# Early diagonal add and record scatter ahead of the sparse/dense branch, with separate row buffers for the last two layer-0 tiles

A Trainium2 kernel in raw Bass, reviewed for correctness before it was run.

## The reference

~~~python
import numpy as np
import jax
import jax.numpy as jnp
def _softmax(x, axis=-1):
    return jax.nn.softmax(x, axis=axis)
def _gelu(x):
    return jax.nn.gelu(x, approximate=True)
def _silu(x):
    return jax.nn.silu(x)
def _sigmoid(x):
    return jax.nn.sigmoid(x)
def _layernorm(x, axis=-1, eps=1e-5):
    m = jnp.mean(x, axis=axis, keepdims=True)
    v = jnp.var(x, axis=axis, keepdims=True)
    return (x - m) / jnp.sqrt(v + eps)
def _scatter_add(tgt, idx, src, axis=0):
    return tgt.at[idx].add(src)
def _segment_sum(src, seg, n):
    return jax.ops.segment_sum(src, seg, n)
kernel_name = 'mk_adj_resnorm_d2_adj_128_313080'
def setup_inputs(seed: int = 0):
    np.random.seed(seed)
    _w = jnp.asarray
    def _rec_inputs():
        import jax
        import jax.numpy as jnp
        _gk = jax.random.key(seed)
        x = -0.000929 + 1 * jax.random.normal(jax.random.fold_in(_gk, 1), (8192, 128), jnp.float32)
        _a = jax.random.bernoulli(jax.random.fold_in(_gk, 2), 0.000488281, (8192, 8192))
        _a = jnp.logical_or(_a, jnp.swapaxes(_a, -1, -2))
        _a = jnp.logical_or(_a, jnp.eye(8192, dtype=bool))
        _af = _a.astype(jnp.float32)
        _af = _af * jax.random.uniform(jax.random.fold_in(_gk, 3), (8192, 8192), jnp.float32, 0.05, 0.0598829)
        adj = _af
        return x, adj
    x, adj = _rec_inputs()
    def _L0_gnn_setup():
        import jax, jax.numpy as jnp
        import numpy as np
        V0, V1, C = (64, 128, 128)
        V = V0 * V1
        key = jax.random.key(seed)
        ks = jax.random.split(key, 8)
        x = jax.random.normal(ks[0], (V, C), dtype=jnp.float32)
        edge_index = jax.random.randint(ks[1], (2, 100), 0, V)
        L = jnp.zeros((2, 2), dtype=jnp.float32)
        mass = jax.random.uniform(ks[2], (V,), dtype=jnp.float32) + 0.5
        evals0 = jax.random.uniform(ks[3], (V0,), dtype=jnp.float32) * 2.0
        evals1 = jax.random.uniform(ks[4], (V1,), dtype=jnp.float32) * 2.0
        evecs = jax.random.normal(ks[5], (V, V), dtype=jnp.float32) / np.float32(np.sqrt(V))
        diffusion_time = jax.random.uniform(ks[6], (2, C), dtype=jnp.float32)
        return {'x': x, 'edge_index': edge_index, 'L': L, 'mass': mass, 'evals0': evals0, 'evals1': evals1, 'evecs': evecs, 'diffusion_time': diffusion_time}
    _L0_gnn_all = _L0_gnn_setup()
    _L0_gnn_in = {k: v for k, v in _L0_gnn_all.items() if k in ('edge_index', 'L', 'mass', 'evals0', 'evals1', 'diffusion_time', )}
    del _L0_gnn_all
    def _L1_gnn_setup():
        import jax, jax.numpy as jnp
        import numpy as np
        N, IN, H, C = (4096, 128, 4, 32)
        HC = H * C
        EDGE_P = 0.008
        def _linear_params(key, fan_in, fan_out, bias=True):
            k1, k2 = jax.random.split(key)
            lim = 1.0 / np.sqrt(fan_in)
            W = jax.random.uniform(k1, (fan_in, fan_out), jnp.float32, -lim, lim)
            if not bias:
                return W
            b = jax.random.uniform(k2, (fan_out,), jnp.float32, -lim, lim)
            return (W, b)
        def _transformer_conv(x, adj, Wq, bq, Wk, bk, Wv, bv, Ws, bs, Wb):
            n = x.shape[0]
            q = (x @ Wq + bq).reshape(n, H, C)
            k = (x @ Wk + bk).reshape(n, H, C)
            v = (x @ Wv + bv).reshape(n, H, C)
            attn = jnp.einsum('nhc,mhc->hnm', q, k) / np.float32(np.sqrt(C))
            mask = adj == 0.0
            neg = jnp.where(mask[None], -jnp.inf, attn)
            m = jnp.max(neg, axis=-1, keepdims=True)
            all_inf = jnp.isneginf(m)
            e = jnp.where(mask[None], 0.0, jnp.exp(neg - jnp.where(all_inf, 0.0, m)))
            denom = jnp.sum(e, axis=-1, keepdims=True)
            alpha = e / jnp.where(denom == 0.0, 1.0, denom)
            out = jnp.einsum('hnm,mhc->hnc', alpha, v)
            out = jnp.transpose(out, (1, 2, 0)).reshape(n, C * H)
            x_r = x @ Ws + bs
            beta = jax.nn.sigmoid(jnp.concatenate([out, x_r, out - x_r], axis=-1) @ Wb)
            return beta * x_r + (1.0 - beta) * out
        key = jax.random.key(seed)
        ks = jax.random.split(key, 7)
        x = jax.random.normal(ks[0], (N, IN), jnp.float32)
        adj = (jax.random.uniform(ks[1], (N, N)) < EDGE_P).astype(jnp.float32)
        Wq, bq = _linear_params(ks[2], IN, HC)
        Wk, bk = _linear_params(ks[3], IN, HC)
        Wv, bv = _linear_params(ks[4], IN, HC)
        Ws, bs = _linear_params(ks[5], IN, HC)
        Wb = _linear_params(ks[6], 3 * HC, 1, bias=False)
        return dict(x=x, adj=adj, Wq=Wq, bq=bq, Wk=Wk, bk=bk, Wv=Wv, bv=bv, Ws=Ws, bs=bs, Wb=Wb)
    _L1_gnn_all = _L1_gnn_setup()
    _L1_gnn_in = {k: v for k, v in _L1_gnn_all.items() if k in ('Wq', 'bq', 'Wk', 'bk', 'Wv', 'bv', 'Ws', 'bs', 'Wb', )}
    del _L1_gnn_all
    return {
        "x": x,
        "adj": adj,
        "L0_gnn_edge_index": _L0_gnn_in["edge_index"],
        "L0_gnn_L": _L0_gnn_in["L"],
        "L0_gnn_mass": _L0_gnn_in["mass"],
        "L0_gnn_evals0": _L0_gnn_in["evals0"],
        "L0_gnn_evals1": _L0_gnn_in["evals1"],
        "L0_gnn_diffusion_time": _L0_gnn_in["diffusion_time"],
        "L1_gnn_Wq": _L1_gnn_in["Wq"],
        "L1_gnn_bq": _L1_gnn_in["bq"],
        "L1_gnn_Wk": _L1_gnn_in["Wk"],
        "L1_gnn_bk": _L1_gnn_in["bk"],
        "L1_gnn_Wv": _L1_gnn_in["Wv"],
        "L1_gnn_bv": _L1_gnn_in["bv"],
        "L1_gnn_Ws": _L1_gnn_in["Ws"],
        "L1_gnn_bs": _L1_gnn_in["bs"],
        "L1_gnn_Wb": _L1_gnn_in["Wb"],
    }
def reference(x, adj, L0_gnn_edge_index, L0_gnn_L, L0_gnn_mass, L0_gnn_evals0, L0_gnn_evals1, L0_gnn_diffusion_time, L1_gnn_Wq, L1_gnn_bq, L1_gnn_Wk, L1_gnn_bk, L1_gnn_Wv, L1_gnn_bv, L1_gnn_Ws, L1_gnn_bs, L1_gnn_Wb):
    import jax
    import jax.numpy as jnp
    def _L0_gnn_ref(x, edge_index, L, mass, evals0, evals1, evecs, diffusion_time):
        import jax, jax.numpy as jnp
        import numpy as np
        V0, V1, C = (64, 128, 128)
        V = V0 * V1
        x_spec = evecs.T @ (x * mass[:, None])
        e0 = jnp.exp(-evals0[:, None] * diffusion_time[0][None, :])
        e1 = jnp.exp(-evals1[:, None] * diffusion_time[1][None, :])
        diffusion_coefs = (e0[:, None, :] * e1[None, :, :]).reshape(V0 * V1, C)
        x_diffuse = evecs @ (diffusion_coefs * x_spec)
        return x_diffuse
    def _L1_gnn_ref(x, adj, Wq, bq, Wk, bk, Wv, bv, Ws, bs, Wb):
        import jax, jax.numpy as jnp
        import numpy as np
        N, IN, H, C = (4096, 128, 4, 32)
        HC = H * C
        EDGE_P = 0.008
        def _linear_params(key, fan_in, fan_out, bias=True):
            k1, k2 = jax.random.split(key)
            lim = 1.0 / np.sqrt(fan_in)
            W = jax.random.uniform(k1, (fan_in, fan_out), jnp.float32, -lim, lim)
            if not bias:
                return W
            b = jax.random.uniform(k2, (fan_out,), jnp.float32, -lim, lim)
            return (W, b)
        def _transformer_conv(x, adj, Wq, bq, Wk, bk, Wv, bv, Ws, bs, Wb):
            n = x.shape[0]
            q = (x @ Wq + bq).reshape(n, H, C)
            k = (x @ Wk + bk).reshape(n, H, C)
            v = (x @ Wv + bv).reshape(n, H, C)
            attn = jnp.einsum('nhc,mhc->hnm', q, k) / np.float32(np.sqrt(C))
            mask = adj == 0.0
            neg = jnp.where(mask[None], -jnp.inf, attn)
            m = jnp.max(neg, axis=-1, keepdims=True)
            all_inf = jnp.isneginf(m)
            e = jnp.where(mask[None], 0.0, jnp.exp(neg - jnp.where(all_inf, 0.0, m)))
            denom = jnp.sum(e, axis=-1, keepdims=True)
            alpha = e / jnp.where(denom == 0.0, 1.0, denom)
            out = jnp.einsum('hnm,mhc->hnc', alpha, v)
            out = jnp.transpose(out, (1, 2, 0)).reshape(n, C * H)
            x_r = x @ Ws + bs
            beta = jax.nn.sigmoid(jnp.concatenate([out, x_r, out - x_r], axis=-1) @ Wb)
            return beta * x_r + (1.0 - beta) * out
        return _transformer_conv(x, adj, Wq, bq, Wk, bk, Wv, bv, Ws, bs, Wb)
    x = _layernorm(x + _L0_gnn_ref(x, L0_gnn_edge_index, L0_gnn_L, L0_gnn_mass, L0_gnn_evals0, L0_gnn_evals1, adj, L0_gnn_diffusion_time), axis=-1)
    x = _layernorm(x + _L1_gnn_ref(x, adj, L1_gnn_Wq, L1_gnn_bq, L1_gnn_Wk, L1_gnn_bk, L1_gnn_Wv, L1_gnn_bv, L1_gnn_Ws, L1_gnn_bs, L1_gnn_Wb), axis=-1)
    return x
_drawn_inputs = setup_inputs
def setup_inputs(seed=0):
    import zlib
    import numpy as np
    out = dict(_drawn_inputs(seed))
    spreads = {'L0_gnn_L': (0.0, 0.1)}
    factors = {'L0_gnn_mass': 200.0,
     'L0_gnn_evals0': 200.0,
     'L0_gnn_evals1': 200.0,
     'L0_gnn_diffusion_time': 200.0,
     'L1_gnn_bq': 8.0,
     'L1_gnn_bk': 200.0}
    for name, (base, spread) in spreads.items():
        noise = np.random.default_rng([zlib.crc32(name.encode()), seed]).standard_normal(out[name].shape)
        drawn = base * np.exp(spread * noise) if base else spread * noise
        out[name] = jnp.asarray(drawn.astype(out[name].dtype))
    for name, factor in factors.items():
        out[name] = (out[name] * factor).astype(out[name].dtype)
    return out
~~~

## The kernel before

This version passed the check below.

Parts that the change does not touch are left out, as marked.

~~~python
from contextlib import ExitStack
import numpy as np
import concourse.bass as bass
from concourse import mybir
F32 = mybir.dt.float32
BF16 = mybir.dt.bfloat16
U32 = mybir.dt.uint32
I32 = mybir.dt.int32
ALU = mybir.AluOpType
ACT = mybir.ActivationFunctionType
AX_X = mybir.AxisListType.X
P = 128
N = 8192
C = 128
T = N // P
V0, V1 = 64, 128
H, HC = 4, 32
BANK = 512
HALF = N // 2
NBUF = 4
EPS = 1e-5
SCALE = float(1.0 / np.sqrt(np.float32(HC)))
FAR = 1e30
CREDIT = 1
SEG = 1024
SEGS = HALF // SEG
NCAND = N // SEG * 8
SLOTS = [k - 1 for k, tiles in ((29, 1), (16, 1), (15, 1), (14, 2), (13, 4), (12, 4), (11, 7), (10, 8), (9, 9), (8, 9),
                            (7, 8), (6, 5), (5, 3), (4, 2)) for _ in range(tiles)]
assert len(SLOTS) == T and SLOTS == sorted(SLOTS, reverse=True)
FEWEST, NCLS = 4, 16
MOST = FEWEST + NCLS - 1
ROW = 260
YW = C + 1
AT_COL, AT_VAL, AT_ID = C, C + NCAND, C + 2 * NCAND
WIDE0 = [sum(SLOTS[:j]) + j for j in range(T + 1)]
RING = 3
WAYS_SLOTS = {ways: [sum(SLOTS[j % ways:j + 1:ways]) for j in range(T)] for ways in (2, RING)}
def runs(key):
# ... lines 40 to 45 left out
    return out
def for_tiles(eng, body, ways, step=None, per=None, after=None):
    if ways == 2:
        parts = runs(lambda j: (SLOTS[j], SLOTS[min(j + 2, T - 1)], j >= T - 2, j < 4))
# ... lines 50 to 66 left out
class Steps:
    def __init__(self, eng, sem, carrier=None):
        self.eng, self.sem, self.base, self.turn, self.k, self.carrier = eng, sem, 0, None, 0, carrier
    def __call__(self, ins, carry=False):
# ... lines 71 to 90 left out
def build_program(nc, x, adj, mass, evals0, evals1, diff_time, Wq, bq, bq_row, Wk, bk, bk_row, Wv, bv, Ws, bs, Wb, out):
    with ExitStack() as ctx:
        def sb(name, shape, dt=F32):
            return ctx.enter_context(nc.sbuf_tensor(name, shape, dt))
        def sem(name):
            return ctx.enter_context(nc.semaphore(name))
        keep = nc.dram_tensor("kept_rows", [N, 2 * C], F32, kind="Internal").ap()
        records = nc.dram_tensor("records", [N, ROW], F32, kind="Internal").ap()
        y_table = nc.dram_tensor("y_table", [N, YW], F32, kind="Internal").ap()
        kv_table = nc.dram_tensor("kv_table", [N, 2 * C], F32, kind="Internal").ap()
        xsq_rows = nc.dram_tensor("xsq_rows", [N, 3 * C], F32, kind="Internal").ap()
        REC = T * ROW
# ... lines 103 to 112 left out
        free_at = [0]
        def carve(words):
            free_at[0] += words
            return arena[:, free_at[0] - words:free_at[0]]
        KMAX = SLOTS[0]
        drawn_y = [carve(SLOTS[b] * YW) for b in range(2)]
        match = carve(KMAX * NCAND)
        assert free_at[0] <= N
        free_at[0] = adj0
        y_prod = [carve(SLOTS[b] * C) for b in range(2)]
        assert free_at[0] <= adj0 + N
        free_at[0] = 0
        drawn_kv = [carve((SLOTS[b] + 1) * 2 * C) for b in range(RING)]
        qk_prod = carve((KMAX + 1) * C)
        ev_prod = [carve((SLOTS[b] + 1) * C) for b in range(RING)]
        summed = carve(N).rearrange("p (t c) -> p t c", c=C)
        free_at[0] = max(free_at[0], adj0 + N)
        cols_all = carve(WIDE0[T]).bitcast(U32)
        lower_all = carve(WIDE0[T])
        xsqkv = [carve(5 * C) for b in range(2)]
        rows_in = [carve(4 * C) for b in range(RING)]
        att = carve(C)
        logits = carve((KMAX + 1) * H)
        assert free_at[0] <= 3 * N + REC
        ident = sb("ident", [P, P])
        mass_sb = sb("mass_sb", [P, T])
        time_col = sb("time_col", [P, 2])
        neg_time = sb("neg_time", [P, 2])
        ev0 = sb("ev0", [P, V0])
        ev1 = sb("ev1", [P, V1])
        decay0 = sb("decay0", [P, V0])
        decay1 = sb("decay1", [P, V1])
        W_all = sb("W_all", [P, 4 * C])
        b_all = sb("b_all", [P, 4 * C])
        bq_col = sb("bq_col", [P, 1])
        bk_col = sb("bk_col", [P, 1])
# ... lines 149 to 209 left out
        NHOT = NCLS * T
# ... lines 211 to 214 left out
        bank = [ctx.enter_context(nc.psum_tensor(f"bank{b}", [P, BANK], F32)) for b in range(8)]
# ... lines 216 to 257 left out
        N_CONST = 14
        N_READY = 2 * SEGS + 6 + 2 * NCLS
# ... lines 260 to 296 left out
        diag_loaded = sem("diag_loaded")
        own_added = sem("own_added")
        xsq_back = [sem(f"xsq_back{b}") for b in range(RING)]
        own_back = [sem(f"own_back{b}") for b in range(RING)]
        cols_back = [sem(f"cols_back{b}") for b in range(RING)]
        drawn2 = [sem(f"drawn2{b}") for b in range(RING)]
        drawn2_used = sem("drawn2_used")
        arg_ready = sem("arg_ready")
        e_ready = sem("e_ready")
        z_ready = sem("z_ready")
        aggregated = sem("aggregated")
        ez_ready = sem("ez_ready")
        blended = sem("blended")
        scale_step = sem("scale_step")
        power_ready = sem("power_ready")
        final_ready = sem("final_ready")
        final_stored = sem("final_stored")
        def dense_sync(sp):
            sp.wait_ge(adj_summed, 2 * T)
            with sp.Fori(0, T) as t:
                for half in range(2):
                    sp.wait_ge(turned_psum[1], (t * 8 + 4 * half - 4 if half else t * 8) + CREDIT)
                    sp.dma_start(adj_buf[half], adj[bass.ds(t * P, P), half * HALF:(half + 1) * HALF])\
                      .then_inc(block_landed[half], 16)
                sp.wait_ge(x1_ready, t + CREDIT)
                sp.dma_start(x_tile[:], x[bass.ds(t * P, P), :]).then_inc(x_landed, 16)
                sp.wait_ge(kept_ready, t + 1 + CREDIT)
                sp.dma_start(keep[bass.ds(t * P, P), :], kept[:]).then_inc(kept_stored, 16)
            sp.wait_ge(kept_stored, 16 * T + CREDIT)
            with sp.Fori(0, T) as t:
                sp.wait_ge(s_masked[0], t * (H * 8) + CREDIT)
                sp.wait_ge(s_masked[1], t * (H * 8) + CREDIT)
                for half in range(2):
                    sp.dma_start(adj_buf[half], adj[bass.ds(t * P, P), half * HALF:(half + 1) * HALF])\
                      .then_inc(block_landed[half], 16)
                sp.wait_ge(res_ready, t + CREDIT)
                sp.dma_start(kept_in[:], keep[bass.ds(t * P, P), :]).then_inc(kept_back, 16)
                sp.wait_ge(res_ready, t + 1 + CREDIT)
                sp.dma_start(out[bass.ds(t * P, P), :], res[:]).then_inc(res_stored, 16)
            sp.wait_ge(res_stored, 16 * T + CREDIT)
        def dense_pool(pool):
            with pool.Fori(0, T) as t:
                pool.wait_ge(var_ready, t + 1)
                pool.tensor_tensor(rstd[:], moments[:, 1:2], minus_half[:, 0:1], ALU.pow).then_inc(rstd_ready, 1)
            with pool.Fori(0, T) as t:
                pool.wait_ge(var2_ready, t + 1)
                pool.tensor_tensor(rstd[:], moments[:, 1:2], minus_half[:, 0:1], ALU.pow).then_inc(rstd2_ready, 1)
        def dense_scalar(act):
            with act.Fori(0, T) as t:
# ... lines 346 to 362 left out
        def dense_tensor(pe):
            with pe.Fori(0, T) as t:
# ... lines 365 to 385 left out
                pe.wait_ge(kept_ready, t + CREDIT)
                pe.transpose(bank[4][:, 0:P], kept[:, 0:C], ident[:]).then_inc(x1T_psum, 1)
                pe.wait_ge(x1T_ready, t + 1)
                pe.matmul(bank[5][:, 0:P], W_all[:, C:2 * C], x1T[:], start=True, stop=True)
# ... lines 390 to 394 left out
            with pe.Fori(0, T) as t:
                pe.wait_ge(q_ready, t + 1)
                for h in range(H):
# ... lines 398 to 411 left out
                    for j in range(16):
                        pe.wait_ge(p_sbuf[j % 2], u * 8 + j // 2 + CREDIT)
                        for i in range(4):
                            k = 4 * j + i
                            tp = pe.transpose(bank[j % 2][:, i * P:(i + 1) * P], scores[:, k * P:(k + 1) * P],
                                              ident[:])
                        tp.then_inc(p_psum[j % 2], 1)
                        if j == 1:
                            pe.wait_ge(head_used, u + CREDIT)
                        if j:
                            add_values(j - 1)
                    add_values(15)
        def dense_vector(dve, step):
            def normalise(src, dst, asked, given, count):
                step(dve.reduce_sum(moments[:, 0:1], src, AX_X))
                step(dve.tensor_scalar(moments[:, 0:1], moments[:, 0:1], 1.0 / C, None, ALU.mult))
                step(dve.tensor_scalar(centred[:], src, moments[:, 0:1], None, ALU.subtract))
                step(dve.scalar_tensor_tensor(out=squares[:], in0=centred[:], scalar=1.0, in1=centred[:],
                                              op0=ALU.mult, op1=ALU.mult, accum_out=moments[:, 1:2]))
                dve.tensor_scalar(moments[:, 1:2], moments[:, 1:2], 1.0 / C, EPS, ALU.mult, ALU.add).then_inc(asked, 1)
                dve.wait_ge(given, count)
                return dve.tensor_scalar(dst, centred[:], rstd[:], None, ALU.mult)
            with dve.Fori(0, T) as t:
                step.enter(t, 5)
                for j in range(8):
                    dve.wait_ge(turned_psum[0], t * 8 + (j + 1) + CREDIT)
                    dve.wait_ge(turned_used[0], t * 8 + j + CREDIT)
                    dve.tensor_copy(turned[0], bank[0][:]).then_inc(turned_sbuf[0], 1)
                dve.wait_ge(turned_used[1], t * 8 + 8 + CREDIT)
                dve.wait_ge(x_landed, t * 16 + 16)
                step(dve.tensor_tensor(pre[:], bank[2][:, 0:C], x_tile[:], ALU.add))
                dve.wait_ge(kept_stored, t * 16 + CREDIT)
                normalise(pre[:], kept[:, 0:C], var_ready, rstd_ready, t + 1).then_inc(x1_ready, 1)
                dve.wait_ge(proj_ready, t + 1)
                dve.tensor_scalar(qT[:, bass.ds(t * P, P)], bank[5][:, 0:P], bq_col[:], None, ALU.add)
                dve.tensor_scalar(kT[:, bass.ds(t * P, P)], bank[5][:, P:2 * P], bk_col[:], None, ALU.add)
                dve.tensor_tensor(v_rows[:, t, :], bank[5][:, 2 * P:3 * P], b_all[:, 3 * C:], ALU.add)
                dve.tensor_tensor(kept[:, C:], bank[5][:, 3 * P:], b_all[:, 0:C], ALU.add).then_inc(kept_ready, 1)
                step.leave(T)
            for h in range(H):
                last = dve.memset(qz[:, h, :], 0.0)
            step(last)
            with dve.Fori(0, T) as t:
# ... lines 455 to 463 left out
                for h in range(H):
# ... lines 465 to 467 left out
                    for j in range(16):
                        dve.wait_ge(s_psum[j % 2], u * 8 + (j // 2 + 1))
                        dve.scalar_tensor_tensor(
                            out=scores[:, j * BANK:(j + 1) * BANK], in0=bank[6 + j % 2][:], scalar=SCALE,
                            in1=adj_buf[j // 8][:, (j % 8) * BANK:(j % 8 + 1) * BANK],
                            op0=ALU.mult, op1=ALU.add).then_inc(s_masked[j % 2], 1)
                    dve.wait_ge(s_masked[0], u * 8 + 8 + CREDIT)
                    dve.wait_ge(s_masked[1], u * 8 + 8 + CREDIT)
# ... lines 476 to 489 left out
                    dve.tensor_scalar(cat[:, 0:C].rearrange("p (c h) -> p h c", h=H)[:, h, :], bank[2][:, 0:HC],
                                      inv[:, h:h + 1], None, ALU.mult).then_inc(head_used, 1)
                dve.wait_ge(head_used, t * H + H + CREDIT)
                dve.wait_ge(kept_back, t * 16 + 16)
                dve.tensor_copy(cat[:, C:2 * C], kept_in[:, C:])
                step(dve.tensor_tensor(cat[:, 2 * C:], cat[:, 0:C], kept_in[:, C:], ALU.subtract))
                step(dve.tensor_tensor(prod[:], cat[:], Wb_rows[:], ALU.mult))
                dve.reduce_sum(beta[:, 0:1], prod[:], AX_X).then_inc(logit_ready, 1)
                dve.wait_ge(beta_ready, t + 1)
                step(dve.tensor_scalar(beta[:, 2:3], beta[:, 1:2], 1.0, None, ALU.add))
                step(dve.reciprocal(beta[:, 3:4], beta[:, 2:3]))
                step(dve.scalar_tensor_tensor(out=prod[:, 0:C], in0=cat[:, 2 * C:], scalar=beta[:, 3:4],
                                              in1=cat[:, 0:C], op0=ALU.mult, op1=ALU.subtract))
                step(dve.tensor_tensor(pre[:], kept_in[:, 0:C], prod[:, 0:C], ALU.subtract))
                dve.wait_ge(res_stored, t * 16 + CREDIT)
                normalise(pre[:], res[:], var2_ready, rstd2_ready, t + 1).then_inc(res_ready, 1)
                step.leave(T)
        def at(first, turn, ways=2):
            return first + ways * turn
        def stored(first, turn, ways=2):
            return 16 * (first // ways) + 16 * turn
        def gathered(first, turn, ways):
            return 16 * SLOTS[first] * turn + 16 * WAYS_SLOTS[ways][first]
        def own_and_slots(first, turn, ways):
            return bass.ds(WIDE0[first] + ways * (SLOTS[first] + 1) * turn, SLOTS[first] + 1)
        def slots_of(first, turn, ways):
            return bass.ds(WIDE0[first] + 1 + ways * (SLOTS[first] + 1) * turn, SLOTS[first])
        def carry(eng, carrier, turn):
            if not isinstance(turn, int):
                eng.sem_inc(carrier, 1)
        def closed(tiles):
            return tiles - 3
        def sparse_sync(sp):
            sp.wait_ge(sorted_out, 16 * T)
            with sp.Fori(0, T) as t:
                sp.dma_start(rec[:, t, :], records[bass.ds(t * P, P), :]).then_inc(record_back, 16)
                sp.wait_ge(record_back, t * 16 + 16)
                carry(sp, carried_sp, t)
# ... lines 528 to 534 left out
            def load(first, turn):
                if first >= RING:
                    load_cols(first, turn)
                b, t = first % RING, at(first, turn, RING)
                sp.dma_start(drawn_kv[b][:, 0:2 * C], kv_table[bass.ds(t * P, P), :]).then_inc(own_back[b], 16)
            sp.wait_ge(drawn_used, RING)
            for first in range(RING):
                load_cols(first, 0)
            for p in range(2):
                sp.wait_ge(xsq_stored[p], 16 * (T // 2))
                sp.wait_ge(kv_stored[p], 16 * (T // 2))
            for_tiles(sp, load, RING)
            sp.wait_ge(final_stored, 16 * T)
        def gather(pool, table, cols, s, to, done):
            pool.indirect_dma_start(out=to, out_offset=None, in_=table,
                                    in_offset=bass.IndirectOffsetOnAxis(ap=cols[:, s:s + 1], axis=0)).then_inc(done, 16)
        def scatter(pool, table, ids, of, done):
            pool.indirect_dma_start(out=table, out_offset=bass.IndirectOffsetOnAxis(ap=ids, axis=0), in_=of,
                                    in_offset=None).then_inc(done, 16)
        def sparse_pool(pool):
            pool.wait_ge(rank_ready, 1)
            for t in range(T):
                pool.wait_ge(own_added, t + 1)
                scatter(pool, records, rank_u[:, t:t + 1], rec[:, t, :], sorted_out)
            pool.wait_ge(y_stored, 16 * 4)
            def draw(first, turn):
                p = first % 2
                pool.wait_ge(draw_ready, at(first, turn) + 1)
                if first >= 2:
                    pool.wait_ge(drawn_used, at(first, turn) - 1)
                carry(pool, carried_pool, turn)
                for s in range(SLOTS[first]):
                    gather(pool, y_table, draw_cols[p], s, drawn_y[p][:, s * YW:(s + 1) * YW], drawn[p])
            for_tiles(pool, draw, 2)
            for p in range(2):
                pool.wait_ge(kv_stored[p], 16 * (T // 2))
            def draw2(first, turn):
                b = first % RING
# ... lines 573 to 580 left out
            def power(now):
# ... lines 582 to 587 left out
                pool.wait_ge(scale_step, n - 1)
                pool.tensor_tensor(shifted, mean_var_all[:, last:now, 0], inv_root, ALU.mult).then_inc(scale_step, 1)
                pool.wait_ge(scale_step, n)
                pool.tensor_scalar(shifted, shifted, -1.0, None, ALU.mult).then_inc(power_ready, 1)
                batches.append(now)
            def close_batch(tiles):
# ... lines 594 to 597 left out
                    power(closed(tiles))
            for_tiles(pool, draw2, RING, after=close_batch)
            pool.wait_ge(final_ready, len(batches) - 1)
            store_out(batches[-2], batches[-1])
            power(T)
            pool.wait_ge(final_ready, len(batches) - 1)
            store_out(batches[-2], batches[-1])
        def sparse_scalar(act):
            def store_xsq(first, turn):
                p, t = first % 2, at(first, turn)
                act.wait_ge(lin_used, t + 1)
                rows = bass.ds(t * P, P)
                act.dma_start(kv_table[rows, :], xsqkv[p][:, 3 * C:]).then_inc(kv_stored[p], 16)
                act.dma_start(xsq_rows[rows, :], xsqkv[p][:, 0:3 * C]).then_inc(xsq_stored[p], 16)
            def layer0(first, turn):
                t = at(first, turn)
                act.wait_ge(mean_ready, t + 1)
                act.activation(root[:], mom[:, 1:2], ACT.Sqrt, bias=eps_col[:]).then_inc(root_ready, 1)
                act.wait_ge(rowT_psum, t + 1)
                act.activation(x1T[:], bank[4][:, 0:P], ACT.Copy).then_inc(rowT_ready, 1)
                if first >= 1:
                    store_xsq(first - 1, turn)
            for_tiles(act, layer0, 2)
            store_xsq(T - 1, 0)
            def exp_z(first, turn):
                act.wait_ge(z_ready, at(first, turn, RING) + 1)
                act.activation(small[:, 20:21], small[:, 16:17], ACT.Exp, scale=-1.0).then_inc(ez_ready, 1)
            def load_rows(first, turn):
                b, t = first % RING, at(first, turn, RING)
                act.dma_start(rows_in[b][:, C:], xsq_rows[bass.ds(t * P, P), :]).then_inc(xsq_back[b], 16)
            def layer1(first, turn):
                if first >= 1:
# ... lines 630 to 635 left out
            for p in range(2):
                act.wait_ge(xsq_stored[p], 16 * (T // 2))
            load_rows(0, 0)
            batches = [0]
# ... lines 640 to 650 left out
        def sparse_tensor(pe):
            def layer0(first, turn):
                p, t = first % 2, at(first, turn)
                pe.wait_ge(drawn_used, t + 1)
                for s in range(SLOTS[first]):
                    pe.matmul(bank[p][:, 0:C], ident[:], y_prod[p][:, s * C:(s + 1) * C], start=s == 0, stop=False)
                pe.matmul(bank[p][:, 0:C], ident[:], rec[:, t, 0:C], start=False, stop=True).then_inc(pre_ready, 1)
                if first >= 1:
                    linear(first - 1, turn)
            def linear(first, turn):
                p, t = first % 2, at(first, turn)
                pe.wait_ge(row_ready, t + 1)
                pe.transpose(bank[4][:, 0:P], xsqkv[p][:, 2 * C:3 * C], ident[:]).then_inc(rowT_psum, 1)
                pe.wait_ge(rowT_ready, t + 1)
                pe.matmul(bank[6 + p][:], x1T[:], W_all[:], start=True, stop=True).then_inc(lin_ready, 1)
            for_tiles(pe, layer0, 2)
            linear(T - 1, 0)
            def layer1(first, turn):
                b = first % RING
                pe.wait_ge(drawn2_used, at(first, turn, RING) + 1)
                for s in range(SLOTS[first] + 1):
                    mm = pe.matmul(bank[b][:, 0:C], ident[:], ev_prod[b][:, s * C:(s + 1) * C], start=s == 0,
                                   stop=s == SLOTS[first])
                mm.then_inc(att_ready, 1)
            for_tiles(pe, layer1, RING)
        def sparse_vector(dve):
            step = Steps(dve, fast_step, carried)
            def wide(ap, n):
                return ap.unsqueeze(2).to_broadcast([P, ap.shape[1], n])
            def over(ap, n):
                return ap.unsqueeze(1).to_broadcast([P, n, ap.shape[1]])
            def choose(first, turn):
# ... lines 683 to 700 left out
            def look_up(first, turn):
# ... lines 702 to 707 left out
                step(dve.tensor_tensor(same, same, over(rec[:, t, AT_VAL:AT_VAL + NCAND], K), ALU.mult))
                dve.tensor_reduce(weight[p][:, 0:K], same, AX_X, ALU.add)
            def weigh_y(first, turn):
                p, t, K = first % 2, at(first, turn), SLOTS[first]
                dve.wait_ge(drawn[p], gathered(first, turn, 2))
                rows = drawn_y[p][:, 0:K * YW].rearrange("p (s w) -> p s w", w=YW)
                dve.tensor_copy(cols_all[:, slots_of(first, turn, 2)], rows[:, :, C])
                dve.tensor_tensor(y_prod[p][:, 0:K * C].rearrange("p (s c) -> p s c", c=C), rows[:, :, 0:C],
                                  wide(weight[p][:, 0:K], C), ALU.mult).then_inc(drawn_used, 1)
            def measure(first, turn):
                dve.wait_ge(pre_ready, at(first, turn) + 1)
                carry(dve, carried, turn)
                step(dve.bn_stats(stats[:], bank[first % 2][:, 0:C]), True)
                dve.bn_aggr(mom[:], stats[:]).then_inc(mean_ready, 1)
            def take_lin(first, turn):
                p, t = first % 2, at(first, turn)
                dve.wait_ge(lin_ready, t + 1)
                if first >= 2:
                    dve.wait_ge(kv_stored[p], stored(first, turn))
                dve.tensor_tensor(xsqkv[p].rearrange("p (a c) -> p a c", c=C)[:, 0:2, :],
                                  bank[6 + p][:, 0:2 * C].rearrange("p (a c) -> p a c", c=C),
                                  b_all[:, 0:2 * C].rearrange("p (a c) -> p a c", c=C), ALU.add)
                dve.tensor_tensor(xsqkv[p][:, 3 * C:], bank[6 + p][:, 2 * C:], b_all[:, 2 * C:], ALU.add)\
                   .then_inc(lin_used, 1)
            def normalise_x1(first, turn):
                p, t = first % 2, at(first, turn)
                dve.wait_ge(root_ready, t + 1)
                if first >= 2:
                    dve.wait_ge(xsq_stored[p], stored(first, turn))
                step(dve.reciprocal(rstd[:], root[:]))
                dve.tensor_scalar(xsqkv[p][:, 2 * C:3 * C], bank[p][:, 0:C], mom[:, 0:1], rstd[:], ALU.subtract, ALU.mult)\
                   .then_inc(row_ready, 1)
            def layer0(first, turn):
                weigh_y(first, turn)
                if first >= 1:
                    measure(first - 1, turn)
                if first + 2 < T:
                    choose(first + 2, turn)
                if first >= 1:
                    normalise_x1(first - 1, turn)
                if first >= 2:
                    take_lin(first - 2, turn)
                if first + 2 < T:
                    look_up(first + 2, turn)
            for t in range(T):
                dve.scalar_tensor_tensor(out=rec[:, t, 0:C], in0=y_rows[:, t, 0:C], scalar=diag[:, t:t + 1],
                                         in1=rec[:, t, 0:C], op0=ALU.mult, op1=ALU.add).then_inc(own_added, 1)
            dve.wait_ge(y_stored, 16 * 4)
            dve.wait_ge(own_added, T)
            step(dve.memset(lower_all, 0.0))
            for t in range(2):
                choose(t, 0)
                look_up(t, 0)
            for_tiles(dve, layer0, 2, step, lambda first: 5 + 2 * -(-SLOTS[first + 2] // 8))
            measure(T - 1, 0)
            normalise_x1(T - 1, 0)
            take_lin(T - 2, 0)
            take_lin(T - 1, 0)
            def layer1(first, turn):
# ... lines 767 to 802 left out
                step.need(most)
                dve.tensor_tensor(lg3, lg3, over(small[:, 0:H], K), ALU.subtract).then_inc(arg_ready, 1)
                if gated:
                    step.need(less)
# ... lines 807 to 811 left out
                dve.tensor_tensor(
                    ev_prod[b][:, 0:K * C].rearrange("p (s h c) -> p s h c", h=H, c=HC),
                    kv[:, :, C:].rearrange("p s (h c) -> p s h c", c=HC),
                    lg3.unsqueeze(3).to_broadcast([P, K, H, HC]), ALU.mult).then_inc(drawn2_used, 1)
                total = step.mark(dve.tensor_reduce(small[:, 4:8], lgT, AX_X, ALU.add))
                if blended_now:
# ... lines 818 to 838 left out
            def sum_z(first):
                dve.scalar_tensor_tensor(out=cat[:], in0=rows_in[first % RING][:, 0:3 * C], scalar=1.0, in1=Wb_rows[:],
                                         op0=ALU.mult, op1=ALU.mult, accum_out=small[:, 16:17]).then_inc(z_ready, 1)
            def mix(first):
                rows = rows_in[first % RING]
# ... lines 844 to 878 left out
        def _(sp):
            def load_block(h, g, b):
                rows = bass.ds((g * NBUF + b) * P, P)
                sp.dma_start(adj_buf[b], adj[rows, h * HALF:(h + 1) * HALF]).then_inc(adj_landed[b], 16)
            load_block(0, 0, 0)
            x_tiles = x.rearrange("(t p) c -> p t c", p=P)
            sp.dma_start(mass_sb[:], mass).then_inc(x_loaded, 16)
            sp.dma_start(rec[:, 0:NBUF, 0:C], x_tiles[:, 0:NBUF, :]).then_inc(x_loaded, 16)
            for b in (1, 2):
                load_block(0, 0, b)
# ... lines 889 to 897 left out
            ):
                sp.dma_start(to, of).then_inc(loaded, 16)
            sp.dma_start(rec[:, NBUF:, 0:C], x_tiles[:, NBUF:, :]).then_inc(x_rest_loaded, 16)
            for b in range(3, NBUF):
                load_block(0, 0, b)
            sp.dma_start(diag[:], adj.rearrange("a b -> (a b)")[0:N * N:N + 1].rearrange("(t p) -> p t", p=P),
                         allow_slow_non_contiguous=True).then_inc(diag_loaded, 16)
            for h in range(2):
                with sp.Fori(1 - h, T // NBUF) as g:
                    for b in range(NBUF):
# ... lines 908 to 911 left out
                        load_block(h, g, b)
            sp.wait_ge(y_copied[0], 8)
            sp.wait_ge(y_copied[1], 8)
            sp.wait_ge(rank_ready, 1)
            for part in range(4):
                tiles = slice(part * T // 4, (part + 1) * T // 4)
                sp.dma_start(y_table[part * N // 4:(part + 1) * N // 4, :].rearrange("(t p) c -> p t c", p=P),
                             y_rows[:, tiles, :]).then_inc(y_stored, 16)
            sp.wait_ge(flag_ready, 1)
            dense = sp.value_load(flag[0:1, 0:1], min_val=0, max_val=1)
# ... lines 922 to 926 left out
        def _(pool):
            for credited in (*turned_psum, *turned_sbuf, *turned_used, x1_ready, kept_ready, kept_stored, *s_masked,
                             res_ready, *p_psum, *p_sbuf, *p_used, head_used, res_stored):
                pool.sem_inc(credited, CREDIT)
            pool.memset(ident[:], 0.0).then_inc(ident_ready, 1)
            pool.memset(minus_half[:], -0.5).then_inc(ident_ready, 1)
            pool.wait_ge(ident_ready, 2)
# ... lines 934 to 957 left out
            def file(h, g, b):
# ... lines 959 to 962 left out
                step(pool.tensor_copy(cand_float[:], cand_col[b][:]))
                step(pool.tensor_tensor(rec[:, t, AT_COL + at:AT_COL + at + SEGS * 8], cand_float[:], seg_start[h][:],
                                        ALU.add))
                pool.tensor_copy(rec[:, t, AT_VAL + at:AT_VAL + at + SEGS * 8], cand_val[b][:]).then_inc(cand_used, 1)
            for h in range(2):
                if h:
                    half_y = yT[:, 0:HALF].rearrange("p (t v) -> p t v", v=V1)
                    pool.wait_ge(y_scaled, 8)
                    pool.tensor_tensor(half_y, half_y, decay1[:].unsqueeze(1).to_broadcast([P, T // 2, V1]), ALU.mult)\
                        .then_inc(y_half, 1)
                with pool.Fori(0, T // NBUF) as g:
                    step.enter(g, 2 * NBUF)
                    for b in range(NBUF):
                        file(h, g, b)
                    step.leave(T // NBUF)
            pool.wait_ge(flag_ready, 1)
            dense = pool.value_load(flag[0:1, 0:1], min_val=0, max_val=1)
            with pool.If(dense):
                dense_pool(pool)
            with pool.Else():
                sparse_pool(pool)
        @block.scalar
        def _(act):
            def weigh(g, b):
                t = g * NBUF + b
                act.activation(xm[b][:], rec[:, t, 0:C], ACT.Copy, scale=mass_sb[:, bass.ds(t, 1)])\
                   .then_inc(xm_ready, 1)
            def count(h, g, b):
                t = g * NBUF + b
                act.wait_ge(adj_landed[b], g * 16 + 16 * (h * (T // NBUF) + 1))
                done = g * NBUF + (h * T + b)
                if h or b or not isinstance(g, int):
                    act.wait_ge(counted, done)
                act.activation(junk[0], adj_buf[b], ACT.Sign, accum_out=n_pos[:, h, bass.ds(t, 1)])
                act.activation(junk[1], adj_buf[b], ACT.Relu, scale=-1.0, accum_out=n_neg[:, h, bass.ds(t, 1)])\
# ... lines 998 to 1023 left out
            for j in range(16):
                act.wait_ge(y_turned[j % 2], j // 2 + 1)
                act.activation(y_rows[:, 4 * j:4 * j + 4, 0:C], bank[j % 2][:].rearrange("p (t c) -> p t c", c=C),
                               ACT.Copy).then_inc(y_copied[j % 2], 1)
            act.wait_ge(cand_used, 2 * T)
            act.wait_ge(counted, 2 * T)
# ... lines 1030 to 1038 left out
        def _(pe):
# ... lines 1040 to 1067 left out
            for j in range(16):
# ... lines 1069 to 1074 left out
                if j >= 2:
                    pe.wait_ge(y_copied[j % 2], j // 2)
                for i in range(4):
                    tp = pe.transpose(bank[j % 2][:, i * P:(i + 1) * P], yT[:, (4 * j + i) * P:(4 * j + i + 1) * P],
                                      ident[:])
                tp.then_inc(y_turned[j % 2], 1)
            for p in range(2):
                pe.wait_ge(y_copied[p], 8)
            pe.wait_ge(bad_ready, 1)
            pe.matmul(bank[6][0:1, 0:1], bad_bf[:], ones[:, 0:1], start=True, stop=True).then_inc(bad_psum, 1)
# ... lines 1085 to 1091 left out
        def _(dve):
            step = Steps(dve, dve_step)
            def find(h, g, blocks):
# ... lines 1095 to 1098 left out
                if h or in_loop:
                    dve.wait_ge(cand_used, done - (NBUF - len(blocks)))
                if in_loop:
                    dve.sem_inc(carried, 1)
# ... lines 1103 to 1106 left out
                last.then_inc(cand_max, len(blocks))
                dve.wait_ge(cand_max, done + len(blocks))
                if in_loop:
                    dve.sem_inc(carried, 1)
# ... lines 1111 to 1147 left out
            NB = NCLS * T // BANK
            for k in range(NB):
                step(dve.tensor_tensor_scan(up[:, k * BANK:(k + 1) * BANK], bank[4 + k][:], no_rows[:],
                                            0.0 if k == 0 else up[:, k * BANK - 1:k * BANK], ALU.add, ALU.add))
            for k in range(NB):
                cut = slice(k * BANK, (k + 1) * BANK)
                last = dve.tensor_tensor(place[:, cut], up[:, cut], bank[4 + k][:], ALU.subtract)
            step(last)
            for k in range(NB):
                cut = slice(k * BANK, (k + 1) * BANK)
                last = dve.tensor_tensor(place[:, cut], place[:, cut], bank[2 + k][:], ALU.add)
            step(last)
            step(dve.tensor_tensor(place, place, hot, ALU.mult))
            step(dve.tensor_reduce(rank[:], place.rearrange("p (k t) -> p t k", k=NCLS), AX_X, ALU.add))
            dve.tensor_copy(y_rows[:, :, C], rank[:])
            dve.tensor_copy(rank_u[:], rank[:]).then_inc(rank_ready, 1)
            step(dve.tensor_tensor(bad_cls[:], up.rearrange("p (k t) -> p k t", k=NCLS)[:, :, T - 1], limit[:], ALU.is_gt))
            step(dve.reduce_sum(bad[:, 1:2], bad_cls[:], AX_X))
            dve.wait_ge(candidates_counted, 1)
            step(dve.tensor_tensor(bad[:, 3:4], bad[:, 2:3], bad[:, 0:1], ALU.not_equal))
            step(dve.tensor_tensor(bad[:, 3:4], bad[:, 3:4], bad[:, 1:2], ALU.add))
            step(dve.reduce_sum(bad_sum[:], bad[:, 3:7], AX_X))
            dve.tensor_copy(bad_bf[:], bad_sum[:]).then_inc(bad_ready, 1)
            dve.wait_ge(bad_psum, 1)
            dve.tensor_scalar(flag[:], bank[6][0:1, 0:1], 0.0, None, ALU.is_gt).then_inc(flag_ready, 1)
            dve.wait_ge(flag_ready, 1)
            dense = dve.value_load(flag[0:1, 0:1], min_val=0, max_val=1)
            with dve.If(dense):
                dense_vector(dve, step)
            with dve.Else():
                sparse_vector(dve)
_INS = ["x", "adj", "L0_gnn_mass", "L0_gnn_evals0", "L0_gnn_evals1", "L0_gnn_diffusion_time",
        "L1_gnn_Wq", "L1_gnn_bq", "L1_gnn_bq_row", "L1_gnn_Wk", "L1_gnn_bk", "L1_gnn_bk_row", "L1_gnn_Wv", "L1_gnn_bv",
        "L1_gnn_Ws", "L1_gnn_bs", "L1_gnn_Wb"]
def kernel(**inputs):
# ... lines 1183 to 1189 left out
    for name in _INS:
# ... lines 1191 to 1195 left out
        args.append(nc.dram_tensor(f"in_{name}_dram", a.shape, _mybir.dt.from_np(a.dtype), kind="ExternalInput").ap())
    args.append(nc.dram_tensor("out_dram", (N, C), F32, kind="ExternalOutput").ap())
# ... lines 1198 to 1201 left out
~~~

## The change

The diagonal contribution to the records and their scatter into rank order do not depend on the sparse/dense decision, so both move ahead of the flag and overlap with computing it. VectorE waits for the copied `y_rows` before the add, and the dense path waits for the stores and scatters before it reuses that memory. The last two layer-0 tiles get their own `xsqkv` buffers, so they no longer wait for the stores of the two tiles before them.

~~~diff
--- before.py
+++ after.py
@@ -128,9 +128,9 @@
         summed = carve(N).rearrange("p (t c) -> p t c", c=C)
         free_at[0] = max(free_at[0], adj0 + N)
         cols_all = carve(WIDE0[T]).bitcast(U32)
         lower_all = carve(WIDE0[T])
-        xsqkv = [carve(5 * C) for b in range(2)]
+        xsqkv = [carve(5 * C) for b in range(4)]
         rows_in = [carve(4 * C) for b in range(RING)]
         att = carve(C)
         logits = carve((KMAX + 1) * H)
         assert free_at[0] <= 3 * N + REC
@@ -310,8 +310,14 @@
         scale_step = sem("scale_step")
         power_ready = sem("power_ready")
         final_ready = sem("final_ready")
         final_stored = sem("final_stored")
+        def gather(pool, table, cols, s, to, done):
+            pool.indirect_dma_start(out=to, out_offset=None, in_=table,
+                                    in_offset=bass.IndirectOffsetOnAxis(ap=cols[:, s:s + 1], axis=0)).then_inc(done, 16)
+        def scatter(pool, table, ids, of, done):
+            pool.indirect_dma_start(out=table, out_offset=bass.IndirectOffsetOnAxis(ap=ids, axis=0), in_=of,
+                                    in_offset=None).then_inc(done, 16)
         def dense_sync(sp):
             sp.wait_ge(adj_summed, 2 * T)
             with sp.Fori(0, T) as t:
                 for half in range(2):
@@ -430,8 +436,10 @@
                                               op0=ALU.mult, op1=ALU.mult, accum_out=moments[:, 1:2]))
                 dve.tensor_scalar(moments[:, 1:2], moments[:, 1:2], 1.0 / C, EPS, ALU.mult, ALU.add).then_inc(asked, 1)
                 dve.wait_ge(given, count)
                 return dve.tensor_scalar(dst, centred[:], rstd[:], None, ALU.mult)
+            dve.wait_ge(y_stored, 16 * 4)
+            dve.wait_ge(sorted_out, 16 * T)
             with dve.Fori(0, T) as t:
                 step.enter(t, 5)
                 for j in range(8):
                     dve.wait_ge(turned_psum[0], t * 8 + (j + 1) + CREDIT)
@@ -507,8 +515,10 @@
         def at(first, turn, ways=2):
             return first + ways * turn
         def stored(first, turn, ways=2):
             return 16 * (first // ways) + 16 * turn
+        def row_buf(first):
+            return xsqkv[first % 2 + (2 if first >= T - 2 else 0)]
         def gathered(first, turn, ways):
             return 16 * SLOTS[first] * turn + 16 * WAYS_SLOTS[ways][first]
         def own_and_slots(first, turn, ways):
             return bass.ds(WIDE0[first] + ways * (SLOTS[first] + 1) * turn, SLOTS[first] + 1)
@@ -544,19 +554,9 @@
                 sp.wait_ge(xsq_stored[p], 16 * (T // 2))
                 sp.wait_ge(kv_stored[p], 16 * (T // 2))
             for_tiles(sp, load, RING)
             sp.wait_ge(final_stored, 16 * T)
-        def gather(pool, table, cols, s, to, done):
-            pool.indirect_dma_start(out=to, out_offset=None, in_=table,
-                                    in_offset=bass.IndirectOffsetOnAxis(ap=cols[:, s:s + 1], axis=0)).then_inc(done, 16)
-        def scatter(pool, table, ids, of, done):
-            pool.indirect_dma_start(out=table, out_offset=bass.IndirectOffsetOnAxis(ap=ids, axis=0), in_=of,
-                                    in_offset=None).then_inc(done, 16)
         def sparse_pool(pool):
-            pool.wait_ge(rank_ready, 1)
-            for t in range(T):
-                pool.wait_ge(own_added, t + 1)
-                scatter(pool, records, rank_u[:, t:t + 1], rec[:, t, :], sorted_out)
             pool.wait_ge(y_stored, 16 * 4)
             def draw(first, turn):
                 p = first % 2
                 pool.wait_ge(draw_ready, at(first, turn) + 1)
@@ -606,10 +606,10 @@
             def store_xsq(first, turn):
                 p, t = first % 2, at(first, turn)
                 act.wait_ge(lin_used, t + 1)
                 rows = bass.ds(t * P, P)
-                act.dma_start(kv_table[rows, :], xsqkv[p][:, 3 * C:]).then_inc(kv_stored[p], 16)
-                act.dma_start(xsq_rows[rows, :], xsqkv[p][:, 0:3 * C]).then_inc(xsq_stored[p], 16)
+                act.dma_start(kv_table[rows, :], row_buf(first)[:, 3 * C:]).then_inc(kv_stored[p], 16)
+                act.dma_start(xsq_rows[rows, :], row_buf(first)[:, 0:3 * C]).then_inc(xsq_stored[p], 16)
             def layer0(first, turn):
                 t = at(first, turn)
                 act.wait_ge(mean_ready, t + 1)
                 act.activation(root[:], mom[:, 1:2], ACT.Sqrt, bias=eps_col[:]).then_inc(root_ready, 1)
@@ -659,9 +659,9 @@
                     linear(first - 1, turn)
             def linear(first, turn):
                 p, t = first % 2, at(first, turn)
                 pe.wait_ge(row_ready, t + 1)
-                pe.transpose(bank[4][:, 0:P], xsqkv[p][:, 2 * C:3 * C], ident[:]).then_inc(rowT_psum, 1)
+                pe.transpose(bank[4][:, 0:P], row_buf(first)[:, 2 * C:3 * C], ident[:]).then_inc(rowT_psum, 1)
                 pe.wait_ge(rowT_ready, t + 1)
                 pe.matmul(bank[6 + p][:], x1T[:], W_all[:], start=True, stop=True).then_inc(lin_ready, 1)
             for_tiles(pe, layer0, 2)
             linear(T - 1, 0)
@@ -721,22 +721,22 @@
                 dve.bn_aggr(mom[:], stats[:]).then_inc(mean_ready, 1)
             def take_lin(first, turn):
                 p, t = first % 2, at(first, turn)
                 dve.wait_ge(lin_ready, t + 1)
-                if first >= 2:
+                if 2 <= first < T - 2:
                     dve.wait_ge(kv_stored[p], stored(first, turn))
-                dve.tensor_tensor(xsqkv[p].rearrange("p (a c) -> p a c", c=C)[:, 0:2, :],
+                dve.tensor_tensor(row_buf(first).rearrange("p (a c) -> p a c", c=C)[:, 0:2, :],
                                   bank[6 + p][:, 0:2 * C].rearrange("p (a c) -> p a c", c=C),
                                   b_all[:, 0:2 * C].rearrange("p (a c) -> p a c", c=C), ALU.add)
-                dve.tensor_tensor(xsqkv[p][:, 3 * C:], bank[6 + p][:, 2 * C:], b_all[:, 2 * C:], ALU.add)\
+                dve.tensor_tensor(row_buf(first)[:, 3 * C:], bank[6 + p][:, 2 * C:], b_all[:, 2 * C:], ALU.add)\
                    .then_inc(lin_used, 1)
             def normalise_x1(first, turn):
                 p, t = first % 2, at(first, turn)
                 dve.wait_ge(root_ready, t + 1)
-                if first >= 2:
+                if 2 <= first < T - 2:
                     dve.wait_ge(xsq_stored[p], stored(first, turn))
                 step(dve.reciprocal(rstd[:], root[:]))
-                dve.tensor_scalar(xsqkv[p][:, 2 * C:3 * C], bank[p][:, 0:C], mom[:, 0:1], rstd[:], ALU.subtract, ALU.mult)\
+                dve.tensor_scalar(row_buf(first)[:, 2 * C:3 * C], bank[p][:, 0:C], mom[:, 0:1], rstd[:], ALU.subtract, ALU.mult)\
                    .then_inc(row_ready, 1)
             def layer0(first, turn):
                 weigh_y(first, turn)
                 if first >= 1:
@@ -748,11 +748,8 @@
                 if first >= 2:
                     take_lin(first - 2, turn)
                 if first + 2 < T:
                     look_up(first + 2, turn)
-            for t in range(T):
-                dve.scalar_tensor_tensor(out=rec[:, t, 0:C], in0=y_rows[:, t, 0:C], scalar=diag[:, t:t + 1],
-                                         in1=rec[:, t, 0:C], op0=ALU.mult, op1=ALU.add).then_inc(own_added, 1)
             dve.wait_ge(y_stored, 16 * 4)
             dve.wait_ge(own_added, T)
             step(dve.memset(lower_all, 0.0))
             for t in range(2):
@@ -974,8 +971,12 @@
                     step.enter(g, 2 * NBUF)
                     for b in range(NBUF):
                         file(h, g, b)
                     step.leave(T // NBUF)
+            pool.wait_ge(rank_ready, 1)
+            for t in range(T):
+                pool.wait_ge(own_added, t + 1)
+                scatter(pool, records, rank_u[:, t:t + 1], rec[:, t, :], sorted_out)
             pool.wait_ge(flag_ready, 1)
             dense = pool.value_load(flag[0:1, 0:1], min_val=0, max_val=1)
             with pool.If(dense):
                 dense_pool(pool)
@@ -1160,8 +1161,13 @@
             step(dve.tensor_tensor(place, place, hot, ALU.mult))
             step(dve.tensor_reduce(rank[:], place.rearrange("p (k t) -> p t k", k=NCLS), AX_X, ALU.add))
             dve.tensor_copy(y_rows[:, :, C], rank[:])
             dve.tensor_copy(rank_u[:], rank[:]).then_inc(rank_ready, 1)
+            for p in range(2):
+                dve.wait_ge(y_copied[p], 8)
+            for t in range(T):
+                dve.scalar_tensor_tensor(out=rec[:, t, 0:C], in0=y_rows[:, t, 0:C], scalar=diag[:, t:t + 1],
+                                         in1=rec[:, t, 0:C], op0=ALU.mult, op1=ALU.add).then_inc(own_added, 1)
             step(dve.tensor_tensor(bad_cls[:], up.rearrange("p (k t) -> p k t", k=NCLS)[:, :, T - 1], limit[:], ALU.is_gt))
             step(dve.reduce_sum(bad[:, 1:2], bad_cls[:], AX_X))
             dve.wait_ge(candidates_counted, 1)
             step(dve.tensor_tensor(bad[:, 3:4], bad[:, 2:3], bad[:, 0:1], ALU.not_equal))
~~~

## The check

The check is the build for the chip, then a run in the instruction-level simulator with its race detector on. The run must end, and the outputs must be finite and agree with the reference within bounds. The ways it can end:

A. it passes
B. a data race: two accesses to the same memory (SBUF, PSUM or DRAM) that nothing orders, a PSUM bank conflict among them
C. a semaphore race: a wait that different increments can meet, or an increment or clear that is not ordered with a wait and can change what the wait sees
D. deadlock or hang: instructions wait on each other for ever, whether the build finds the cycle, the simulator stops, or the run times out
E. NaN or inf turns up in an output or on the way
F. wrong values: finite, but they differ from the reference by more than the check allows
G. a read of memory that was never written or still holds another tile's data, or an access out of bounds
H. the build refuses the kernel: no space, an operand or instruction that the hardware rules do not allow, or a check of the builder such as low-precision accumulation
I. the chip stops the program with an error

## The review, before the run

**Space.** `SLOTS` sums to 543, so `WIDE0[T]` is 607. The layer-1 carving ends at 15360 + 3712 + 7680 + 8192 = 34944 words. No placement of the two adjacency halves puts `adj0 + N` above 33024. Adding 607 + 607 + 2560 + 1536 + 128 + 116 gives 40498, against a limit of 41216. The assert holds, and the shifted `rows_in`, `att` and `logits` stay in space that is free after the flag and the `y_stored` wait.

**Row buffers.** `row_buf(first)` is used by the transpose, both stores, `take_lin` and `normalise_x1`. The runs split at `j >= T - 2`, so a looped `first` never stands for tile 62 or 63. The calls with `first - 1` and `first - 2` therefore resolve to the same buffer on every engine. Tiles 62 and 63 are the first users of `xsqkv[2]` and `xsqkv[3]` after the flag, so dropping their waits is safe.

**Store counts.** Tile 60 waits for 480 on `kv_stored[0]`. Tile 62's store is issued only after `lin_used` has passed that point, so its increments cannot meet that wait. The final waits ask for 512, which is every increment.

**Bank reuse.** `bank[6 + p]` is still guarded, because `normalise_x1(t)` follows `take_lin(t - 2)` in VectorE order.

**Diagonal add.** `y_rows` is ordered by the new `y_copied[p] >= 8` waits. The same chain passes through ACT's earlier reads of `rec[:, t, 0:C]`. Writing column `C` of `y_rows`, or columns 0 to 127 of `rec`, touches bytes disjoint from ACT's candidate read. The wait on `diag_loaded` is not shown. Every visible line after the rank is free of it, so it very probably sits earlier.

**Deadlock.** VectorE waits for ACT copies that depend on TensorE transposes. No visible line makes these depend on anything VectorE does after `rank_ready`. The Pool queue waits for `rank_ready` and `own_added`, both given before `bad_ready`. No cycle appears.

**Records in DRAM.** SP still waits for `sorted_out >= 16 * T` before reading them back. It waits for the flag before overwriting `rec`, which covers ACT's candidate read.

**Least trusted place: the scatter's read of the candidate values.** The scatter reads all of `rec[:, t, :]`, including the part GpSimd writes in `file`:

`pool.tensor_copy(rec[:, t, AT_VAL + at:AT_VAL + at + SEGS * 8], cand_val[b][:]).then_inc(cand_used, 1)`

This copy is not wrapped in `step`. `step.enter(g, 2 * NBUF)` confirms two steps per file, one for `cand_float` and one for the `AT_COL` add. A later file's steps cover earlier copies, but nothing follows the copy for h = 1, t = 63. Only `cand_used >= 128` proves that it is complete.

Before the change, the Pool queue reached the scatter through `flag_ready`. That chain ran back through `bad_psum`, `bad_ready` and `candidates_counted` to ACT's `act.wait_ge(cand_used, 2 * T)`. Now the Pool queue waits only for `rank_ready` and `own_added`.

VectorE issues both before `dve.wait_ge(candidates_counted, 1)`. ACT's `y_copied` increments also precede its `cand_used` wait. VectorE's visible wait in `find` is for buffer reuse and appears to stop at 2T − 4 = 124. No visible line restores the edge.

Being on one queue is not an answer. The Trainium skill's GPSIMD Engine Reference says consecutive Pool instructions are not a barrier between the Q7 cores, and that completion only gates whatever waits on the semaphore. The code itself uses waits between dependent Pool operations, as with `scale_step`. The last scatter can therefore read the `AT_VAL` columns of tile 63 unordered with their write. In time the copy probably finishes long before, so values would likely be right, but a happens-before detector should object. A hidden wait on `cand_used` before the rank would clear it.

**Numerics.** The arithmetic is unchanged.

Chances: A 0.38, B 0.50, C 0.03, D 0.03, E 0.01, F 0.02, G 0.01, H 0.01, I 0.01.

Forecast: B

## The result

The version failed with a data race.

~~~text
RaceCondition: Single-core race (core 0)
READ(arena) without proper synchronization with prior op WRITE(arena) which is Pool instruction #445, but this READ is only synchronized with Pool instructions through #444. The current op is SDMA packets on SWDGE queue 0 (qPoolDynamic) engines 0,1,2,3,4,5,6,7,8,9,10,11,12,13,14,15 (#63 on engine 0).
Prior Instruction I-1097 :  PL TensorCopy out=[dt.float32@arena_set:R[Pool_tmp_1102][[41280, 128], [1, 32]]] in=[dt.float32@cand_val3_set:[[32, 128], [1, 32]]]  update:S[cand_used]++1
Current Instruction I-1362 :  PL DMACopy out=[dt.float32@records_set:[[260, 8192], [1, 260]]] in=[dt.float32@arena_set+24572:[[41280, 128], [1, 260]], dt.uint32@rank_u_set+63:[[64, 128], [1, 1]], R[Pool_last_index_1360]] queue=qPoolDynamic mode=Copy oob_is_err=True cce_op=AluOpType.bypass single_packet=False ant_dge_precooked=False  update:S[sorted_out]+=16
~~~

## The repair

A later version passed the same check. Against the failing version:

~~~diff
--- before.py
+++ after.py
@@ -966,18 +966,19 @@
                     half_y = yT[:, 0:HALF].rearrange("p (t v) -> p t v", v=V1)
                     pool.wait_ge(y_scaled, 8)
                     pool.tensor_tensor(half_y, half_y, decay1[:].unsqueeze(1).to_broadcast([P, T // 2, V1]), ALU.mult)\
                         .then_inc(y_half, 1)
                 with pool.Fori(0, T // NBUF) as g:
                     step.enter(g, 2 * NBUF)
                     for b in range(NBUF):
                         file(h, g, b)
                     step.leave(T // NBUF)
+            pool.wait_ge(cand_used, 2 * T)
             pool.wait_ge(rank_ready, 1)
             for t in range(T):
                 pool.wait_ge(own_added, t + 1)
                 scatter(pool, records, rank_u[:, t:t + 1], rec[:, t, :], sorted_out)
             pool.wait_ge(flag_ready, 1)
             dense = pool.value_load(flag[0:1, 0:1], min_val=0, max_val=1)
             with pool.If(dense):
                 dense_pool(pool)
             with pool.Else():
~~~

## Why

**The fault.** The record scatter moved ahead of the flag, but the completion wait that the flag had carried did not move with it. The moved code on the Pool queue is `pool.wait_ge(rank_ready, 1)`, then per tile `pool.wait_ge(own_added, t + 1)` and `scatter(pool, records, rank_u[:, t:t + 1], rec[:, t, :], sorted_out)`.

The scatter reads a whole 260-word row. Columns 192 to 255 (`AT_VAL` is 128 + 64, and `NCAND` is 64) are written in `file` by `pool.tensor_copy(rec[:, t, AT_VAL + at:AT_VAL + at + SEGS * 8], cand_val[b][:])`. That copy is not wrapped in `step`. Its only visible completion signal is `.then_inc(cand_used, 1)`.

**Matching the message.** The prior write copies 32 words (`SEGS * 8` = 4 × 8) from `cand_val3_set` and updates `cand_used`, so it is this copy with b = 3. The reader takes its ids from `rank_u_set+63`, so it is the scatter of t = 63. It reads 260 words from `arena_set+24572`, which fits: 63 × 260 = 16380 plus a base of 8192.

Only the files of t = 63 write that row's candidate columns, so the copy ran with g = 15 (15 × 4 + 3 = 63). It must be the h = 1 pass, because an h = 0 copy is followed by 64 more files whose steps are waited for.

The tool says the read is ordered with Pool through #444, and the copy is #445. In code order the stepped `AT_COL` add stands directly before the copy. #444 is therefore most likely that add, covered by the wait that belongs to its `step`. That is an inference, since the body of `Steps` is left out. Earlier copies lie at or below #444, which explains why the scatters of t = 0 to 62 raised nothing.

**Why the old order passed.** The scatter used to stand in `sparse_pool`, after `pool.wait_ge(flag_ready, 1)`. VectorE sets the flag after `dve.wait_ge(bad_psum, 1)`, which follows `bad_ready`, which follows `dve.wait_ge(candidates_counted, 1)`. ACT has `act.wait_ge(cand_used, 2 * T)`, and presumably raises `candidates_counted` after it in lines left out. The flag thus also proved that all 128 copies were done.

The new waits do not prove that. `rank_ready` and `own_added` are both issued before VectorE's wait on `candidates_counted`. The `y_copied` increments behind `own_added` are issued on ACT before its `cand_used` wait.

**The repair.** The single added line `pool.wait_ge(cand_used, 2 * T)` restores the edge directly. `file` increments `cand_used` once per call, and there are 2 × 16 × 4 = 128 calls, which is `2 * T`. `cand_used` is not in the list of semaphores given `CREDIT`, so 128 is reached only when every copy has completed.

This cures the race: no scatter is issued before the copies have landed. It cannot block on itself, because every copy stands earlier on the same queue.

The repair touches nothing else. The `row_buf` change, the extra `xsqkv` buffers and the dense path's new waits have nothing to do with this fault. The early diagonal add bears on it only in that it lets `own_added` come before the flag. All of them remain in the version that passed.

**Not settled.** The report shows missing ordering. It does not show that stale data was read.

## On a chip

Whether it does harm there is not shown: if the last scatter read before the copy had landed, its rows would carry old `AT_VAL` words into `records`, and the sparse path would then use wrong weights. The Trainium skill's GPSIMD Engine Reference says an instruction's completion gates only what waits on its semaphore, and no such wait stood between this copy and the DMA. Nothing shown measures how likely it is; the 63 scatters and the `own_added` waits in between make a stale read improbable in time.

## The review in hindsight

The review was right. The deciding step was to ask what `flag_ready` had proved besides the flag, trace it back to `act.wait_ge(cand_used, 2 * T)`, and see that `rank_ready` and `own_added` are issued before `candidates_counted`. It then used `step.enter(g, 2 * NBUF)` to show that the copy is the one unstepped operation, so only the last one, at t = 63, stays open. The tool named that same pair.

The review cited two statements of the skill page. The one about the Q7 cores speaks of a Pool instruction that reads, while the reader here is SDMA packets on `qPoolDynamic`. The one that applies directly is the other: completion gates what waits on the instruction's semaphore. The 0.38 left on A rested on a possible wait in lines left out, which the text shown could not exclude.

## What to carry to other kernels

When work moves ahead of a flag or branch, list everything the old wait ordered through its chain, not only the value it announced, and compare that with the new waits. In a loop whose steps wait for earlier operations, look at the final operation of the final trip: if it is not itself stepped, no later step in the loop covers it. A DMA issued from the same queue as its producer still needs a wait or an explicit drain that covers the producer's completion, directly or through a chain of waits.
